# A change to a kernel

A Trainium2 kernel in raw Bass. Each change is traced through the code before it is run; then its result is given, and at the end why.

## The inputs

The reference program's inputs, by name, type and shape:

~~~text
L0_attn_x: float32 [2, 1024, 128]
L0_attn_Wq: float32 [128, 1024]
L0_attn_Wkv: float32 [128, 2048]
L0_attn_Wo: float32 [1024, 128]
L0_attn_bo: float32 [128]
L0_attn_rel_emb: float32 [32, 16]
L0_ffn_gate_w: float32 [8, 128]
L0_ffn_w1: float32 [8, 128, 256]
L0_ffn_w2: float32 [8, 256, 128]
L0_ffn_w3: float32 [8, 128, 256]
L1_attn_ln_gamma: float32 [128]
L1_attn_ln_beta: float32 [128]
L1_attn_light_qkv_w: float32 [128, 1536]
L1_attn_light_out_w: float32 [512, 128]
L1_attn_q_route_tok: float32 [128]
L1_attn_kv_route_tok: float32 [128]
L1_attn_heavy_gamma: float32 [128]
L1_attn_heavy_q_w: float32 [128, 512]
L1_attn_heavy_kv_w: float32 [8, 128, 128]
L1_attn_heavy_null_kv: float32 [2, 8, 64]
L1_attn_heavy_out_w: float32 [512, 128]
L1_attn_null_q_token: float32 [128]
L1_ffn_w_gate: float32 [352, 128]
L1_ffn_w_up: float32 [352, 128]
L1_ffn_w_down: float32 [128, 352]
~~~

## The kernel

This version passes the check below. Parts that the changes do not touch are left out, as marked.

~~~python
import math
from contextlib import ExitStack
import concourse.bass as bass
from concourse import mybir
FP32 = mybir.dt.float32
FP16 = mybir.dt.float16
I32 = mybir.dt.int32
ALU = mybir.AluOpType
ACT = mybir.ActivationFunctionType
AX = mybir.AxisListType
ds = bass.ds
P = 128
# ... lines 13 to 16 left out
BANK = 512
# ... lines 18 to 24 left out
WINDOW = 64
MASKED = -1e30
SLOTS = 128
# ... lines 28 to 41 left out
    def tensor(self, pe):
        pass
# ... lines 44 to 49 left out
class Constants(Beside):
    def __init__(self, nc, S, held, x, rel_emb, bucket_onehot):
        self.S, self.x, self.rel_emb, self.bucket_onehot = S, x, rel_emb, bucket_onehot
        sem = nc.alloc_semaphore
# ... lines 54 to 69 left out
    def gpsimd(self, pool):
# ... lines 71 to 73 left out
        pool.affine_select(out=ident[:, :], in_=ident[:, :], compare_op=ALU.not_equal, fill=1.0,
                           base=0, pattern=[[-1, P]], channel_multiplier=1).then_inc(self.ident_ready, 1)
    def tensor(self, pe):
        pe.wait_ge(self.got_emb, 32)
        for c in range(4):
            pe.matmul(self.bias_ps[:, c, :], self.emb[:, :], self.onehot[:, c * BANK:(c + 1) * BANK],
                      start=True, stop=True).then_inc(self.vec_ready, 1)
        pe.wait_ge(self.ident_ready, 1)
# ... lines 82 to 89 left out
def normalize(nc, S, name, out_T=None, gamma=None, beta=None, src=None, dst=None, beside=None):
    src = S.X if src is None else src
    dst = S.XN if dst is None else dst
    stats_done, aggregated, eps_added, rooted, inverted, normed, turned, copied = S.norm_sems
    calls, turned_calls = S.norm_calls
    S.norm_calls = (calls + 1, turned_calls + (out_T is not None))
    PER = 4
    groups = TILES // PER
    with ExitStack() as held:
# ... lines 99 to 113 left out
        def _(dve):
            def statistics(g):
# ... lines 116 to 123 left out
                dve.tensor_scalar(var[:, tiles], mv[:, tiles, 1], LN_EPS, None, ALU.add).then_inc(eps_added, 1)
            def scale(g):
                tiles = slice(PER * g, PER * g + PER)
                dve.wait_ge(rooted, groups * calls + g + 1)
                dve.reciprocal(rstd[:, tiles], std[:, tiles]).then_inc(inverted, 1)
                dve.wait_ge(inverted, groups * calls + g + 1)
                for i in range(PER * g, PER * g + PER):
                    dve.tensor_scalar(dst[:, i, :], src[:, i, :], mv[:, i, 0:1], rstd[:, i:i + 1],
                                      ALU.subtract, ALU.mult).then_inc(normed, 1)
# ... lines 133 to 139 left out
        def _(act):
# ... lines 141 to 145 left out
            if out_T is not None:
                for g in range(groups):
                    act.wait_ge(turned, TILES * turned_calls + PER * (g + 1))
                    cols = out_T[g]
                    if gamma is None:
                        act.activation(cols, ps[:, g, :], ACT.Copy).then_inc(copied, 1)
# ... lines 152 to 161 left out
def bias_attention(nc, S, Wq, Wkv, Wo, bo, gate_w):
    KB = SEQ // P
    TILE_STEPS = TPB
    UNITS = L0_PAIRS * BATCH
    STEPS = UNITS * TILE_STEPS
    LOOK, RING = 2, 3
    PER_GROUP, GROUP_RING, FLAT_RING = 2, 3, 2
# ... lines 169 to 172 left out
    PROJ, V_PARTS, OUT_PARTS = 4, 2, 2
    COPIES = PROJ + V_PARTS
    sem = nc.alloc_semaphore
# ... lines 176 to 184 left out
    with ExitStack() as held:
# ... lines 186 to 193 left out
        inv = held.enter_context(nc.sbuf_tensor("row_inv", [P, RING, 2], FP32))
# ... lines 195 to 202 left out
        out_ps = held.enter_context(nc.psum_tensor("out_ps", [P, BANK], FP32))
        proj = held.enter_context(nc.psum_tensor("proj", [P, BANK], FP32))
# ... lines 205 to 213 left out
        def _(sp):
            def load(pair):
# ... lines 216 to 219 left out
                for h in range(2):
                    sp.dma_start(table[:, parity, h, :],
                                 toeplitz_rows(S.bias_vec, 2 * pair + h)).then_inc(tables_in[parity], 16)
            def move(G):
# ... lines 224 to 226 left out
                for src in range(QUADS):
                    for dst in range(QUADS):
                        sp.dma_start(probsT1[dst * BLOCK:(dst + 1) * BLOCK, G % GROUP_RING, :, src, :],
                                     flat[src * BLOCK:(src + 1) * BLOCK, G % FLAT_RING, :, dst, :]).then_inc(moved[G % 2], 16)
# ... lines 231 to 236 left out
            for G in range(GROUPS):
                move(G)
                pair, part = divmod(G, BATCH * TILE_STEPS // PER_GROUP)
                if part == 0 and 0 < pair < L0_PAIRS - 1:
                    sp.wait_ge(biased, 2 * TILE_STEPS * BATCH * pair)
                    load(pair + 1)
        @block.tensor
        def _(pe):
            def qk(m):
                u, t = divmod(m, TILE_STEPS)
                b = u % BATCH
                if t == 0:
                    pe.wait_ge(proj_copied, COPIES * u + PROJ)
# ... lines 250 to 264 left out
            def project(u, n):
                which, half = divmod(n, 2)
                b, parity = u % BATCH, (u // BATCH) % 2
                if n == 0:
                    pe.wait_ge(weights_in[parity], 48 * (u // 4 + 1))
                if u > 0:
                    bank_free(u, n)
                if which == 1:
                    tokens = S.XT[:, b * SEQ + half * BANK:b * SEQ + (half + 1) * BANK]
                else:
                    tokens = backwards(S.XT, b * SEQ + SEQ - 1 - half * BANK, BANK)
                pe.matmul(product(u, n), W[:, parity, which, :], tokens, start=True, stop=True).then_inc(projected, 1)
            def project_v(u, part):
                b, parity = u % BATCH, (u // BATCH) % 2
                if u > 0:
                    bank_free(u, PROJ + part)
                dst = product(u, PROJ + part)
                for n in range(KB // V_PARTS):
                    lo = b * SEQ + (KB // V_PARTS * part + n) * P
                    last = pe.matmul(dst[:, n * P:(n + 1) * P], S.XT[:, lo:lo + P], W[:, parity, 2, :],
                                     start=True, stop=True)
                last.then_inc(projected, 1)
# ... lines 287 to 350 left out
        def _(dve):
            def bias_max(m, h):
# ... lines 353 to 360 left out
                dve.tensor_tensor_reduce(probs[:, m % RING, h, :], scores[:, h, :], table[:, parity, h, t * P:t * P + SEQ],
                                         -1.0, 3e38, ALU.add, ALU.min, neg_max[:, m % RING, h:h + 1]).then_inc(biased, 1)
            def invert_sum(m, h):
                dve.wait_ge(exp_done, 2 * m + h + 1)
                dve.reciprocal(inv[:, m % RING, h:h + 1], sums[:, m % RING, h:h + 1]).then_inc(sums_inverted, 1)
# ... lines 366 to 372 left out
            def store_half(n):
# ... lines 374 to 376 left out
                dve.tensor_copy(OT[:, b, hi - BANK:hi], backwards(out_ps, BANK - 1, BANK)).then_inc(half_stored, 1)
            def add_out(u, part):
# ... lines 379 to 383 left out
                dve.tensor_tensor(rows, rows, proj[:, :], ALU.add).then_inc(out_added, 1)
# ... lines 385 to 409 left out
        def _(pool):
            pool.wait_ge(bo_in, 16)
            pool.tensor_tensor(S.X[:, :, :], S.X[:, :, :], bo_rows[:, None, :].broadcast_to([P, TILES, DIM]),
                               ALU.add).then_inc(bo_added, 1)
            for m in range(STEPS):
                for h in range(2):
                    pool.wait_ge(sums_inverted, 2 * m + h + 1)
                    pool.tensor_tensor(probs[:, m % RING, h, :], probs[:, m % RING, h, :],
                                       inv[:, m % RING, h:h + 1].broadcast_to([P, SEQ]), ALU.mult).then_inc(probs_scaled, 1)
        @block.scalar
        def _(act):
            def exponent(m, h):
                act.wait_ge(biased, 2 * m + h + 1)
                if m >= RING:
                    act.wait_ge(sums_inverted, 2 * (m - RING) + h + 1)
                act.activation(probs[:, m % RING, h, :], probs[:, m % RING, h, :], ACT.Exp, bias=neg_max[:, m % RING, h:h + 1],
                               scale=-1.0, accum_out=sums[:, m % RING, h:h + 1]).then_inc(exp_done, 1)
            def copy_turned(m):
# ... lines 428 to 431 left out
                act.activation(probsT0[:, G % GROUP_RING, :, s * P:(s + 1) * P],
                               turned[:, :].rearrange("p (a b) -> p a b", b=P), ACT.Copy).then_inc(turned_copied, 1)
            def copy_projection(u, n):
                b = u % BATCH
                act.wait_ge(projected, COPIES * u + n + 1)
                if n < PROJ:
                    which, half = divmod(n, 2)
                    cols = (qT, kT)[which][:, b, half * BANK:(half + 1) * BANK]
                    act.activation(cols, product(u, n), ACT.Copy,
                                   scale=DH ** -0.5 if which == 0 else 1.0).then_inc(proj_copied, 1)
                else:
                    lo = KB // V_PARTS * (n - PROJ)
                    if n == PROJ and u >= BATCH:
                        act.wait_ge(pv_done, (u - 1) * TILE_STEPS // PER_GROUP)
                    act.activation(v[:, b, lo:lo + KB // V_PARTS, :].rearrange("p a b -> p (a b)"),
                                   product(u, n), ACT.Copy).then_inc(proj_copied, 1)
# ... lines 448 to 460 left out
def experts(nc, S, w1, w2, w3):
# ... lines 462 to 464 left out
    sem = nc.alloc_semaphore
    logits_ready = sem("logits_ready")
    chain, shifted, exped, weights_ready = sem("router_chain"), sem("router_shifted"), sem("router_exp"), sem("router_done")
# ... lines 468 to 470 left out
    with ExitStack() as held:
        logits = held.enter_context(nc.sbuf_tensor("logits", [P, TILES, EXPERTS], FP32))
        top = held.enter_context(nc.sbuf_tensor("route_max", [P, TILES], FP32))
        shift = held.enter_context(nc.sbuf_tensor("route_shift", [P, TILES, EXPERTS], FP32))
        expd = held.enter_context(nc.sbuf_tensor("route_exp", [P, TILES, EXPERTS], FP32))
        total = held.enter_context(nc.sbuf_tensor("route_sum", [P, TILES], FP32))
        inv = held.enter_context(nc.sbuf_tensor("route_inv", [P, TILES], FP32))
# ... lines 478 to 541 left out
        def _(act):
            act.wait_ge(shifted, 1)
# ... lines 544 to 557 left out
        def _(dve):
            links = [0]
            def link(ins):
                links[0] += 1
                ins.then_inc(chain, 1)
                dve.wait_ge(chain, links[0])
# ... lines 564 to 566 left out
            dve.tensor_tensor(shift[:, :, :], logits[:, :, :], top[:, :, None].broadcast_to([P, TILES, EXPERTS]),
                              ALU.subtract).then_inc(shifted, 1)
            dve.wait_ge(exped, 1)
            link(dve.tensor_reduce(total[:, :], expd[:, :, :], AX.X, ALU.add))
            link(dve.reciprocal(inv[:, :], total[:, :]))
            link(dve.tensor_tensor(prob[:, :, :], expd[:, :, :], inv[:, :, None].broadcast_to([P, TILES, EXPERTS]), ALU.mult))
# ... lines 573 to 580 left out
            link(dve.tensor_reduce(rank[:, :, :], beaten[:, :, :, :], AX.X, ALU.add))
            link(dve.scalar_tensor_tensor(weight[:, :, :], rank[:, :, :], 2.0, prob[:, :, :], ALU.is_lt, ALU.mult))
            def gate(k, j, half):
# ... lines 584 to 586 left out
                dve.tensor_tensor(hidden[:, j % 2, half, :], silu[:, half, :], hidden_ps[:, half, 1, :],
                                  ALU.mult).then_inc(gated, 1)
            def add(k, j, e):
# ... lines 590 to 592 left out
                for t in range(4):
                    i = 4 * (j % CHUNKS) + t
                    ins = dve.scalar_tensor_tensor(S.X[:, i, :], y_ps[:, j % 2, t * P:(t + 1) * P],
                                                   weight[:, i, ds(e, 1)], S.X[:, i, :], ALU.mult, ALU.add)
                ins.then_inc(added, 1)
            def steps(k0, e0, last_loop):
                for j in range(PER_LOOP):
# ... lines 600 to 602 left out
                    add(k0 + j, j, e0 + j // CHUNKS)
# ... lines 604 to 608 left out
def window_attention(nc, S):
    R = S.route
    EARLY = 4
    HP, TP = 2, 4
    PAD = WINDOW
    KW, PADDED = P + 2 * PAD, SEQ + 2 * PAD
# ... lines 615 to 617 left out
    LOOK, AHEAD, RING = 3, 2, 4
    PROJ = 4
    V_PARTS = [range(0, 2), range(2, 4), range(4, 6), range(6, VB)]
    NV = len(V_PARTS)
    sem = nc.alloc_semaphore
    projected, proj_copied = sem("l_projected"), sem("l_proj_copied")
    v_ready, v_copied, padded = sem("l_v_ready"), sem("l_v_copied"), sem("l_padded")
# ... lines 625 to 629 left out
    DESCENT = {s: EARLY + s for s in range(len(R.temps) - 1 - EARLY)}
    FIRST_CHOICE = len(DESCENT) + 1
    CHOICE = {FIRST_CHOICE + n: n for n in range(R.ROUNDS) if FIRST_CHOICE + n < STEPS}
    with ExitStack() as held:
# ... lines 634 to 642 left out
        inv = held.enter_context(nc.sbuf_tensor("l_inv", [P, RING, HP, 2], FP32))
# ... lines 644 to 646 left out
        out_ps = held.enter_context(nc.psum_tensor("l_out_ps", [P, BANK], FP32))
        sum_ps = held.enter_context(nc.psum_tensor("cd_sum_ps", [P, BANK], FP32))
        proj = held.enter_context(nc.psum_tensor("l_proj", [P, BANK], FP32))
        v_ps = held.enter_context(nc.psum_tensor("l_v_ps", [P, BANK], FP32))
        block = held.enter_context(nc.Block())
        PARTS = [(n // 2, n % 2) for n in range(PROJ)]
        FIRST_PROJ = [scores[:, 0, :], scores[:, 1, :], turned[:, 0, :], turned[:, 1, :]]
        W = S.light_qkv
# ... lines 655 to 662 stand in the diff
            sp.dma_start(S.score_dram.rearrange("r (j c) -> (r j) c", c=R.SUB), R.e[:, :]).then_inc(R.hops, 16)
            sp.wait_ge(R.hops, R.SCORE_OUT)
            sp.dma_start(R.score4[:, :], S.score_dram).then_inc(R.hops, 16)
            sp.dma_start(R.left[:, 0, :], S.score_dram).then_inc(R.hops, 16)
        @block.gpsimd
        def _(pool):
            pool.memset(masks[:, :, :], 0.0).then_inc(masks_zeroed, 1)
            for b in range(2):
# ... lines 671 to 673 left out
            pool.affine_select(out=masks[:, :, :], in_=masks[:, :, :], compare_op=ALU.is_ge, fill=MASKED, base=0,
                               pattern=[[0, 3], [1, KW]], channel_multiplier=-1).then_inc(mask_link, 1)
            pool.wait_ge(mask_link, 1)
            pool.affine_select(out=masks[:, :, :], in_=masks[:, :, :], compare_op=ALU.is_ge, fill=MASKED,
                               base=2 * WINDOW, pattern=[[0, 3], [-1, KW]], channel_multiplier=1).then_inc(mask_link, 1)
# ... lines 679 to 681 left out
            for s in range(STEPS):
# ... lines 683 to 685 left out
                pool.tensor_tensor(probs_n[:, s % RING, :, :, :].rearrange("p h t k -> p (h t) k"),
                                   probs[:, s % RING, :, :, :].rearrange("p h t k -> p (h t) k"),
                                   inv[:, s % RING, :, :].rearrange("p h t -> p (h t)")[:, :, None].broadcast_to([P, HP * 2, KW]),
                                   ALU.mult).then_inc(scaled, 1)
        @block.tensor
        def _(pe):
            def qk(s):
                u, tp = s // TP, s % TP
                b = u % BATCH
                if tp == 0:
                    pe.wait_ge(proj_copied, PROJ * (u + 1))
# ... lines 697 to 702 left out
                                         qT[h * DH:(h + 1) * DH, b, qt * P:(qt + 1) * P],
                                         kT[h * DH:(h + 1) * DH, b, qt * P:qt * P + KW], start=True, stop=True)
                last.then_inc(scores_ready, 1)
            def project(u, n):
                which, half = PARTS[n]
                pair, b = u // BATCH, u % BATCH
                if n == 0 and u == 0:
                    pe.wait_ge(R.qkv_in, 48)
# ... lines 711 to 725 stand in the diff
                pe.wait_ge(scaled, s + 1)
                if s >= 1:
                    pe.wait_ge(turned_copied, s)
                for h in range(HP):
                    for t in range(2):
                        for kb in range(2):
                            n = 2 * t + kb
                            last = pe.transpose(turned[:, h, n * P:(n + 1) * P],
                                                probs_n[:, s % RING, h, t, kb * P:(kb + 1) * P], S.ident[:, :])
                last.then_inc(turned_ready, 1)
            def pv(s):
# ... lines 737 to 739 left out
                if tp == 0:
                    pe.wait_ge(v_copied, NV * (u + 1))
                if s >= 1:
                    pe.wait_ge(stored, s)
                for t in range(2):
                    qt = 2 * tp + t
                    for kb in range(2):
                        for h in range(HP):
                            last = pe.matmul(out_ps[h * DH:(h + 1) * DH, t * P:(t + 1) * P],
                                             v[:, b, qt + kb, h * DH:(h + 1) * DH], probsT[:, s % 2, h, t, kb, :],
                                             start=kb == 0, stop=kb == 1)
                last.then_inc(pv_done, 1)
            def sum_exponentials(n):
                pe.wait_ge(R.expd, n + 1)
                pe.matmul(sum_ps[:, 0:1], R.same_row[:, :], R.part[:, :], start=True, stop=True).then_inc(R.summed, 1)
# ... lines 755 to 782 stand in the diff
        @block.vector
        def _(dve):
            def mask_max(s):
                tp = s % TP
                dve.wait_ge(scores_ready, s + 1)
                if s >= RING:
                    dve.wait_ge(exp_done, s - RING + 1)
                dve.nop(nofuse=True)
                for h in range(HP):
                    for t in range(2):
                        qt = 2 * tp + t
                        m = 1 if qt == 0 else 2 if qt == TPB - 1 else 0
                        ins = dve.tensor_tensor_reduce(neg[:, s % RING, h, t, :], scores[:, h, t * KW:(t + 1) * KW],
                                                       masks[:, m, :], -1.0, 3e38, ALU.add, ALU.min,
                                                       neg_max[:, s % RING, h, t:t + 1])
                ins.then_inc(masked, 1)
            def invert(s):
# ... lines 800 to 802 left out
                dve.reciprocal(inv[:, s % RING, :, :], sums[:, s % RING, :, :]).then_inc(inverted, 1)
            def store(s):
                u, tp = s // TP, s % TP
                pair, b = u // BATCH, u % BATCH
                dve.wait_ge(pv_done, s + 1)
                cols = b * SEQ + tp * 2 * P
                dve.tensor_copy(S.OTL[:, pair, cols:cols + 2 * P], out_ps[:, 0:2 * P]).then_inc(stored, 1)
            links = [0]
            def link(ins):
                links[0] += 1
                ins.then_inc(R.chain, 1)
                dve.wait_ge(R.chain, links[0])
# ... lines 815 to 836 stand in the diff
                dve.nop(nofuse=True)
                dve.match_replace(R.left[:, (n + 1) % 2, :], R.best8[:, :], R.left[:, n % 2, :], -1.0).then_inc(R.chosen8, 1)
                dve.wait_ge(R.chosen8, 2 * n + 2)
                dve.nop(nofuse=True)
            start_descent()
            for n in range(EARLY):
                descend(n)
            dve.wait_ge(masks_ready, 2)
            for s in range(LOOK):
                mask_max(s)
            for s in range(AHEAD):
                invert(s)
            for s in range(STEPS):
                if s in DESCENT:
                    descend(DESCENT[s])
                if s + LOOK < STEPS:
                    mask_max(s + LOOK)
# ... lines 854 to 857 left out
                if s + AHEAD < STEPS:
                    invert(s + AHEAD)
# ... lines 860 to 863 left out
        def _(act):
            def exponent(s):
                act.wait_ge(masked, s + 1)
                if s >= RING:
                    act.wait_ge(scaled, s - RING + 1)
                    act.wait_ge(inverted, s - RING + 1)
                for h in range(HP):
                    for t in range(2):
                        ins = act.activation(probs[:, s % RING, h, t, :], neg[:, s % RING, h, t, :], ACT.Exp,
                                             bias=neg_max[:, s % RING, h, t:t + 1], scale=-1.0,
                                             accum_out=sums[:, s % RING, h, t:t + 1])
                ins.then_inc(exp_done, 1)
            def copy_turned(s):
# ... lines 877 to 879 left out
                act.activation(probsT[:, s % 2, :, :, :, :].rearrange("p h t a b -> p (h t a b)"),
                               turned[:, :, :].rearrange("p h n -> p (h n)"), ACT.Copy).then_inc(turned_copied, 1)
            def copy_projection(u, n):
                which, half = PARTS[n]
                b = u % BATCH
                act.wait_ge(projected, PROJ * u + n + 1)
                lo = half * BANK
                if which == 0:
                    ins = act.activation(qT[:, b, lo:lo + BANK], product(u, n), ACT.Copy, scale=DH ** -0.5)
                else:
                    ins = act.activation(kT[:, b, PAD + lo:PAD + lo + BANK], product(u, n), ACT.Copy)
                ins.then_inc(proj_copied, 1)
            def copy_v(u, part):
# ... lines 893 to 924 stand in the diff
                    copy_projection((PROJ + s + LOOK) // PROJ, (s + LOOK) % PROJ)
                if u + 1 < UNITS:
                    copy_v(u + 1, tp)
class Combine(Beside):
    def __init__(self, nc, S, held):
        self.S = S
        self.out_ready, self.added = nc.alloc_semaphore("c_out_ready"), nc.alloc_semaphore("c_added")
        self.ps = held.enter_context(nc.psum_tensor("c_ps", [P, 4, BANK], FP32))
    def tensor(self, pe):
        for i in range(TILES):
            b, t = i // TPB, i % TPB
            pe.matmul(self.ps[:, i // 4, (i % 4) * P:(i % 4 + 1) * P], self.S.slotT[:, b, t * P:(t + 1) * P],
                      self.S.heavy[:, b, :], start=True, stop=True).then_inc(self.out_ready, 1)
    def before_group(self, dve, g):
        dve.wait_ge(self.out_ready, 4 * g + 4)
        rows = self.S.X[:, 4 * g:4 * g + 4, :].rearrange("p a b -> p (a b)")
        dve.tensor_tensor(rows, rows, self.ps[:, g, :], ALU.add).then_inc(self.added, 1)
        dve.wait_ge(self.added, g + 1)
class Route:
    ROWS, SUB = 4, 32
    ROUNDS = SLOTS // 8
    LOGK = math.log(SLOTS * 9.0 / 8.0)
    S_OUT, S_IN, SCORE_OUT, SCORE_IN, RANK_OUT, RANK_IN = 16, 48, 64, 96, 112, 144
    def __init__(self, nc, held):
        cur, self.temps = 4.0, []
        for _ in range(20):
            self.temps.append(max(cur, 0.03))
            cur = max(cur * 0.7, 0.03)
        self.temps.append(cur)
        sem = nc.alloc_semaphore
# ... lines 955 to 991 stand in the diff
        sem = nc.alloc_semaphore
        self.tok_in, self.s_ready, self.s_copied = sem("tok_in"), sem("s_ready"), sem("s_copied")
        self.blocks_ready, self.blocks_copied = sem("blocks_ready"), sem("blocks_copied")
        self.own_link, self.gb_in = sem("own_link"), sem("ln_gb_in")
        self.toks = held.enter_context(nc.sbuf_tensor("toks", [P, 2], FP32))
        self.s_rows = held.enter_context(nc.sbuf_tensor("s_rows", [2, TOKENS], FP32))
        self.s_ps = held.enter_context(nc.psum_tensor("s_ps", [2, 3, BANK], FP32))
        self.blocks_ps = held.enter_context(nc.psum_tensor("blocks_ps", [P, BANK], FP32))
    def sync(self, sp):
        R, S, a = self.S.route, self.S, self.a
# ... lines 1002 to 1013 left out
        sp.dma_start(R.s[:, :], S.s_dram.rearrange("r (j c) -> (r j) c", c=R.SUB)).then_inc(R.hops, 16)
        sp.dma_start(R.s4[:, :], S.s_dram.rearrange("r (b n) -> (r b) n", b=BATCH)).then_inc(R.hops, 16)
    def gpsimd(self, pool):
        R = self.S.route
        for b in range(BATCH):
            for side in (0, SEQ + WINDOW):
                pool.memset(self.S.XLT[:, b, side:side + WINDOW], 0.0).then_inc(R.edges_zeroed, 1)
        pool.memset(R.own4[:, :], 1.0).then_inc(self.own_link, 1)
        pool.wait_ge(self.own_link, 1)
        pool.affine_select(out=R.own4[:, :], in_=R.own4[:, :], compare_op=ALU.is_ge, fill=0.0, base=0,
                           pattern=[[1, P]], channel_multiplier=-R.SUB).then_inc(self.own_link, 1)
        pool.wait_ge(self.own_link, 2)
        pool.affine_select(out=R.own4[:, :], in_=R.own4[:, :], compare_op=ALU.is_ge, fill=0.0, base=R.SUB - 1,
                           pattern=[[-1, P]], channel_multiplier=R.SUB).then_inc(R.own_ready, 1)
    def tensor(self, pe):
        R, S = self.S.route, self.S
        pe.wait_ge(self.tok_in, 32)
        for c in range(4):
            if c == 3:
                pe.wait_ge(self.s_copied, 1)
            pe.matmul(self.s_ps[:, c % 3, :], self.toks[:, :], S.XT[:, c * BANK:(c + 1) * BANK],
                      start=True, stop=True).then_inc(self.s_ready, 1)
        pe.wait_ge(R.own_ready, 1)
        pe.matmul(self.blocks_ps[:, 0:P], R.own4[:, :], R.own4[:, :], start=True, stop=True).then_inc(self.blocks_ready, 1)
    def vector(self, dve):
        R = self.S.route
# ... lines 1040 to 1046 left out
def route_slots(nc, S, a):
    R = S.route
    ROWS = R.ROWS
    sem = nc.alloc_semaphore
    hops, chain, iota_ready, ranked = R.hops, sem("slots_chain"), sem("iota_ready"), sem("ranked")
# ... lines 1052 to 1054 left out
    with ExitStack() as held:
# ... lines 1056 to 1067 left out
        light_ps = held.enter_context(nc.psum_tensor("light_ps", [P, TILES // 4, BANK], FP32))
# ... lines 1069 to 1083 left out
        def _(pool):
            pool.memset(ones4[:, :], 1.0).then_inc(iota_ready, 1)
            pool.iota(number[:, :], pattern=[[1, SLOTS]], base=1, channel_multiplier=0,
                      allow_small_or_imprecise_dtypes=True).then_inc(iota_ready, 1)
            pool.iota(slot_of_p[:, :], pattern=[[1, 1]], base=1, channel_multiplier=1,
                      allow_small_or_imprecise_dtypes=True).then_inc(iota_ready, 1)
            pool.wait_ge(null_in, 16)
            pool.affine_select(out=null_rows[:, :, :], in_=null_row[:, None, :].broadcast_to([ROWS, BATCH, DIM]),
                               compare_op=ALU.is_equal, fill=0.0, base=0, pattern=[[-1, BATCH], [0, DIM]],
                               channel_multiplier=1).then_inc(null_ready, 1)
        @block.tensor
        def _(pe):
            def project_light(g):
                for i in range(4 * g, 4 * g + 4):
                    b, t = i // TPB, i % TPB
                    dst = light_ps[:, g, (i % 4) * P:(i % 4 + 1) * P]
                    for pair in range(L1_PAIRS):
                        pe.matmul(dst, S.OTL[:, pair, i * P:(i + 1) * P], R.light_wo[:, pair, :], start=pair == 0,
# ... lines 1102 to 1117 left out
        def _(dve):
            links = [0]
            def link(ins):
                links[0] += 1
                ins.then_inc(chain, 1)
                dve.wait_ge(chain, links[0])
# ... lines 1124 to 1128 left out
            dve.tensor_tensor(slot4[:, :], place[:, :], chosen[:, :], ALU.mult).then_inc(ranked, 1)
            dve.tensor_tensor(gain[:, 1, :], R.score4[:, :], gain[:, 0, :], ALU.add).then_inc(ranked, 1)
# ... lines 1131 to 1138 left out
            def add_light(g):
                dve.wait_ge(light_ready, g + 1)
                rows = S.X[:, 4 * g:4 * g + 4, :].rearrange("p a b -> p (a b)")
                dve.tensor_tensor(rows, rows, light_ps[:, g, :], ALU.add).then_inc(light_added, 1)
# ... lines 1143 to 1149 left out
def routed_attention(nc, S, a):
    ROWS, KEYS = 4, SLOTS + 1
# ... lines 1152 to 1154 left out
    sem = nc.alloc_semaphore
    w_in, picked, picked_copied = sem("h_in"), sem("h_picked"), sem("h_picked_copied")
    kvw_turned, kvw_copied, chain, nv_ready = sem("kvw_turned"), sem("kvw_copied"), sem("h_chain"), sem("null_v_ready")
# ... lines 1158 to 1163 left out
    with ExitStack() as held:
# ... lines 1165 to 1186 left out
        top = held.enter_context(nc.sbuf_tensor("h_top", [P, L1_HEADS], FP32))
# ... lines 1188 to 1190 left out
        inv = held.enter_context(nc.sbuf_tensor("h_inv", [P, L1_HEADS], FP32))
# ... lines 1192 to 1310 left out
        def _(act):
            act.wait_ge(kvw_turned, 1)
            for half in range(2):
                act.activation(kvwT[:, 4 * half:4 * half + 4, :].rearrange("p a b -> p (a b)"), ps[:, 4 + half, :],
                               ACT.Copy).then_inc(kvw_copied, 1)
# ... lines 1316 to 1320 left out
            for b in range(BATCH):
                act.wait_ge(qk_turned, b + 1)
                act.activation(qT[:, b, :, :].rearrange("p a b -> p (a b)"), ps[:, 3, :], ACT.Copy).then_inc(qk_copied, 1)
                act.activation(kT[:, b, :, 0:SLOTS], ps[:, 4, :].rearrange("p (a b) -> p a b", b=P),
                               ACT.Copy).then_inc(qk_copied, 1)
# ... lines 1326 to 1330 left out
            def copy_probs(b):
# ... lines 1332 to 1334 left out
                for n in range(2):
                    act.activation(pT[:, 4 * n:4 * n + 4, :].rearrange("p a b -> p (a b)"), ps[:, 5 + n, :],
                                   ACT.Copy).then_inc(p_copied, 1)
                act.activation(p_nullT[:, :], ps[0:L1_HEADS, 7, 0:P], ACT.Copy).then_inc(p_copied, 1)
            def copy_output(b):
# ... lines 1340 to 1342 left out
                act.activation(o[:, :], ps[:, OUT_BANK[b], :], ACT.Copy).then_inc(o_copied, 1)
            def copy_turned_output(b):
# ... lines 1345 to 1347 left out
                act.activation(oT[:, :, :].rearrange("p a b -> p (a b)"), ps[:, OUT_T_BANK[b], :], ACT.Copy).then_inc(o_turned_copied, 1)
# ... lines 1349 to 1357 left out
        def _(dve):
            links = [0]
            def link(ins):
                links[0] += 1
                ins.then_inc(chain, 1)
                dve.wait_ge(chain, links[0])
# ... lines 1364 to 1369 left out
            dve.tensor_reduce(ssq[:, :], sq[:, :, :], AX.X, ALU.add).then_inc(squared, 1)
# ... lines 1371 to 1373 left out
            for row in range(ROWS):
                dve.tensor_scalar(xs[:, row, :], got[:, row, 0:DIM], rnorm[:, row:row + 1], DIM ** 0.5,
                                  ALU.mult, ALU.mult).then_inc(normed, 1)
# ... lines 1377 to 1408 left out
            for b in range(BATCH):
# ... lines 1410 to 1424 left out
                dve.tensor_tensor(pr[:, :, :], ex[:, :, :], inv[:, :, None].broadcast_to([P, L1_HEADS, KEYS]),
                                  ALU.mult).then_inc(p_ready, 1)
            for b in range(BATCH):
                dve.wait_ge(y_ready, b + 1)
                dve.tensor_scalar(S.heavy[:, b, :], ps[:, Y_BANK[b], 0:DIM], got[:, b, DIM + 2 * ROPE:DIM + 2 * ROPE + 1], None,
                                  ALU.mult).then_inc(y_done, 1)
def fp4_scale_and_round(dve, link, first_wait, work, src):
    top, inv, y, expo, scale, magic, rounded = work
    shape = [src.shape[0], src.shape[1], 16]
    link(dve.tensor_reduce(top, src, AX.X, ALU.max, apply_absolute_value=True))
# ... lines 1435 to 1442 left out
class Fp4Weights:
# ... lines 1444 to 1449 left out
        sem = nc.alloc_semaphore
        self.loaded, self.chain, self.rounded, self.unshifted, self.done = (
            sem("fw_in"), sem("fw_chain"), sem("fw_rounded"), sem("fw_unshifted"), sem("fw_done"))
# ... lines 1453 to 1462 left out
    def jobs(self):
        for j, (raw, out) in enumerate(((self.gate_up_raw[:, :, :, :].rearrange("p a b c -> p (a b c)"),
# ... lines 1465 to 1467 left out
            y, expo, magic, value = [w[0:rows, n, 0:cols].rearrange("p (b n) -> p b n", n=16)
# ... lines 1469 to 1475 left out
    def vector(self, dve):
        links = [0]
        def link(ins):
            links[0] += 1
            ins.then_inc(self.chain, 1)
            dve.wait_ge(self.chain, links[0])
        dve.wait_ge(self.loaded, 48)
        for raw, out, rows, cols, work in self.jobs():
            fp4_scale_and_round(dve, link, lambda: None, work, raw.rearrange("p (b n) -> p b n", n=16)).then_inc(self.rounded, 1)
    def gpsimd(self, pool):
        for j, (raw, out, rows, cols, work) in enumerate(self.jobs()):
            scales, shift, value = work[4:]
            pool.wait_ge(self.rounded, j + 1)
            pool.tensor_tensor(value, value, shift, ALU.subtract).then_inc(self.unshifted, 1)
            pool.wait_ge(self.unshifted, j + 1)
            pool.tensor_tensor(out.rearrange("p (b n) -> p b n", n=16), value,
                               scales[:, :, None].broadcast_to([rows, cols // 16, 16]), ALU.mult).then_inc(self.done, 1)
def fp4_ffn(nc, S, out):
# ... lines 1494 to 1504 left out
    sem = nc.alloc_semaphore
    chain, rounded_ready, unshifted, rounded_done = sem("f_chain"), sem("f_rounded"), sem("f_unshifted"), sem("f_job_done")
# ... lines 1507 to 1509 left out
    with ExitStack() as held:
# ... lines 1511 to 1515 left out
        magic = held.enter_context(nc.sbuf_tensor("f_magic", [P, 2, COLS], FP32))
# ... lines 1517 to 1530 left out
        def work(rows, cols, ring):
# ... lines 1532 to 1657 left out
        def _(pool):
            def finish(j, rows, cols, ring, dst):
                top, inv, y, expo, scales, shift, value = work(rows, cols, ring)
# ... lines 1661 to 1677 left out
        def _(dve):
            def begin(j, rows, cols, ring, src):
                step = [0]
                def link(ins):
                    step[0] += 1
                    ins.then_inc(chain, 1)
                    dve.wait_ge(chain, LINKS * j + step[0])
# ... lines 1685 to 1694 left out
            def add(g, ring):
# ... lines 1696 to 1719 left out
        S.fp4_weights = Fp4Weights(nc, kept, a["L1_ffn_w_gate"], a["L1_ffn_w_up"], a["L1_ffn_w_down"])
# ... lines 1721 to 1728 left out
        S.XN = S.src[:, :, 0:DIM]
        normalize(nc, S, "ln2", chunks(S.XT))
        S.route = Route(nc, held)
        with (nc.sbuf_tensor("XLT", [P, BATCH, SEQ + 2 * WINDOW], FP32) as S.XLT,
              nc.sbuf_tensor("light_qkv", [P, 3 * L1_HEADS * DH], FP32) as S.light_qkv):
# ... lines 1734 to 1742 left out
        S.XN = S.XT[:, :].rearrange("p (i d) -> p i d", d=DIM)
        normalize(nc, S, "ln3", beside=lambda stack: Combine(nc, S, stack))
def program(nc, a, out):
    S = Shared()
    S.X = nc.alloc_sbuf_tensor("X", [P, TILES, DIM], FP32)
    S.XT = nc.alloc_sbuf_tensor("XT", [P, TOKENS], FP32)
    S.ident = nc.alloc_sbuf_tensor("ident", [P, P], FP32)
    S.gateT = nc.alloc_sbuf_tensor("gateT", [P, EXPERTS], FP32)
    S.wo_in, S.gate_in = nc.alloc_semaphore("wo_in"), nc.alloc_semaphore("gate_in")
    S.s_dram = nc.dram_tensor("s_dram", [2, TOKENS], FP32, kind="Internal").ap()
    S.score_dram = nc.dram_tensor("score_dram", [4, SEQ], FP32, kind="Internal").ap()
    S.rank_dram = nc.dram_tensor("rank_dram", [4, SEQ], FP32, kind="Internal").ap()
    S.bias_vec = nc.dram_tensor("bias_vec", [L0_HEADS, 2 * SEQ], FP32, kind="Internal").ap()
    S.norm_sems = [nc.alloc_semaphore(f"norm_{n}") for n in
                   ("stats", "aggregated", "eps_added", "rooted", "inverted", "normed", "turned", "copied")]
    S.norm_calls = (0, 0)
# ... lines 1759 to 1782 left out
~~~

## The check

Each version is built for the chip and then run in the instruction-level simulator with its race detector on. The run must end, and the outputs must be finite and agree with the reference within bounds. A version can fail by a data race, a semaphore race, a deadlock, NaN or inf, wrong values, a read of memory that it has not written, or a refusal by the build. The simulator fills memory that was never written with NaN and refuses most reads of bytes that still belong to an earlier tile.

## Change 1, to the kernel above

~~~diff
--- before.py
+++ after.py
@@ -655,8 +655,11 @@
         def weights(which, pair):
             lo = which * L1_HEADS * DH + pair * P
             return W[:, lo:lo + P]
+        FIRST_V = [v_ps, proj, out_ps, v_ps]
         def product(u, n):
             return FIRST_PROJ[n] if u == 0 else proj[:, :]
+        def v_product(u, part):
+            return FIRST_V[part] if u == 0 else v_ps
         @block.sync
         def _(sp):
             sp.wait_ge(R.scored, 1)
@@ -711,15 +714,19 @@
                     pe.wait_ge(R.edges_zeroed, 2 * BATCH)
                 if u > 0:
                     pe.wait_ge(proj_copied, PROJ * u + n)
+                if u == 1 and n == 0:
+                    pe.wait_ge(v_copied, 2)
                 lo = PAD + half * BANK
                 pe.matmul(product(u, n), weights(which, pair), S.XLT[:, b, lo:lo + BANK],
                           start=True, stop=True).then_inc(projected, 1)
             def project_v(u, part):
                 pair, b = u // BATCH, u % BATCH
-                if NV * u + part > 0:
+                if u > 0:
                     pe.wait_ge(v_copied, NV * u + part)
+                elif part == NV - 1:
+                    pe.wait_ge(v_copied, 1)
                 for n, kb in enumerate(V_PARTS[part]):
-                    last = pe.matmul(v_ps[:, n * P:(n + 1) * P], S.XLT[:, b, kb * P:(kb + 1) * P], weights(2, pair),
+                    last = pe.matmul(v_product(u, part)[:, n * P:(n + 1) * P], S.XLT[:, b, kb * P:(kb + 1) * P], weights(2, pair),
                                      start=True, stop=True)
                 last.then_inc(v_ready, 1)
             def turn_probs(s):
@@ -755,28 +762,33 @@
             pe.wait_ge(padded, 4)
             pe.wait_ge(R.max_reduced, 1)
             pe.matmul(sum_ps[:, 0:1], R.own4[:, :], R.smax4[:, :], start=True, stop=True).then_inc(R.max_spread, 1)
-            pe.wait_ge(R.chain, 2)
-            for n in range(PROJ):
+            pe.wait_ge(R.chain, 1)
+            project(0, 0)
+            sum_exponentials(0)
+            for n in range(1, 3):
                 project(0, n)
-                if n % 2 == 1:
-                    sum_exponentials(n // 2)
-            for part in range(NV):
+            sum_exponentials(1)
+            project(0, 3)
+            for part in range(2):
                 project_v(0, part)
-                if part % 2 == 1:
-                    sum_exponentials(2 + part // 2)
-            for n in range(LOOK):
-                project(1, n)
+            sum_exponentials(2)
+            for part in range(2, NV):
+                project_v(0, part)
+            project(1, 0)
+            sum_exponentials(3)
             for s in range(LOOK):
                 qk(s)
+                if s + 1 < LOOK:
+                    project(1, s + 1)
             for s in range(STEPS):
                 u, tp = s // TP, s % TP
+                if s in DESCENT:
+                    sum_exponentials(DESCENT[s])
                 turn_probs(s)
                 if PROJ + s + LOOK < PROJ * UNITS:
                     project((PROJ + s + LOOK) // PROJ, (s + LOOK) % PROJ)
                 if u + 1 < UNITS:
                     project_v(u + 1, tp)
-                if s in DESCENT:
-                    sum_exponentials(DESCENT[s])
                 if s + LOOK < STEPS:
                     qk(s + LOOK)
                 pv(s)
@@ -815,22 +827,23 @@
             def start_descent():
                 dve.wait_ge(R.hops, R.S_IN)
                 dve.tensor_reduce(R.smax4[:, :], R.s4[:, :], AX.X, ALU.max).then_inc(R.max_reduced, 1)
-                link(dve.memset(R.m[:, :], 0.0))
+                dve.memset(R.c[:, :], -R.temps[0] * R.LOGK)
                 dve.memset(R.w[:, :], 0.0).then_inc(R.shifted, 1)
                 dve.wait_ge(R.max_spread, 1)
                 link(dve.tensor_copy(R.smax[:, :], sum_ps[:, 0:1]))
             def descend(n):
-                temp = R.temps[n]
-                dve.tensor_scalar(R.c[:, :], R.m[:, :], -1.0, temp * R.LOGK, ALU.mult, ALU.add)
-                dve.wait_ge(R.summed, n + 1)
-                add_scaled_log(dve, link, R.log, R.a[:, :], sum_ps[:, 0:1], -temp, R.c[:, :])
+                dve.wait_ge(R.logged, n + 1)
+                if n > 0:
+                    dve.wait_ge(R.chain, links[0])
+                link(dve.scalar_tensor_tensor(R.neg_a[:, :], R.log[:, :], R.temps[n], R.c[:, :], ALU.mult, ALU.add))
                 if n + 2 < len(R.temps):
-                    dve.tensor_scalar(R.relu[:, :], R.s[:, :], R.a[:, :], 0.0, ALU.add, ALU.max)
-                    link(dve.scalar_tensor_tensor(R.m[:, :], R.a[:, :], -1.0, R.smax[:, :], ALU.mult, ALU.min))
-                    dve.scalar_tensor_tensor(R.w[:, :], R.s[:, :], R.m[:, :], R.relu[:, :], ALU.subtract,
-                                             ALU.subtract).then_inc(R.shifted, 1)
+                    link(dve.tensor_scalar(R.m[:, :], R.neg_a[:, :], R.smax[:, :], None, ALU.min))
+                    dve.tensor_scalar(R.w[:, :], R.s[:, :], R.neg_a[:, :], R.m[:, :], ALU.min,
+                                      ALU.subtract).then_inc(R.shifted, 1)
+                    dve.tensor_scalar(R.c[:, :], R.m[:, :], -R.temps[n + 1] * R.LOGK, None, ALU.add).then_inc(R.chain, 1)
+                    links[0] += 1
                 else:
-                    dve.tensor_scalar(R.w[:, :], R.s[:, :], R.a[:, :], 0.0, ALU.add, ALU.min).then_inc(R.shifted, 1)
+                    dve.tensor_scalar(R.w[:, :], R.s[:, :], R.neg_a[:, :], 0.0, ALU.subtract, ALU.min).then_inc(R.shifted, 1)
             def choose8(n):
                 dve.max(R.best8[:, :], R.left[:, n % 2, :]).then_inc(R.chosen8, 1)
                 dve.wait_ge(R.chosen8, 2 * n + 1)
@@ -893,32 +906,42 @@
                 act.wait_ge(v_ready, NV * u + part + 1)
                 kbs = V_PARTS[part]
                 act.activation(v[:, u % BATCH, kbs[0]:kbs[-1] + 1, :].rearrange("p a b -> p (a b)"),
-                               v_ps[:, 0:len(kbs) * P], ACT.Copy).then_inc(v_copied, 1)
+                               v_product(u, part)[:, 0:len(kbs) * P], ACT.Copy).then_inc(v_copied, 1)
             def exponentials(n):
                 act.wait_ge(R.shifted, n + 1)
                 if n + 1 < len(R.temps):
                     act.activation(R.e[:, :], R.w[:, :], ACT.Exp, scale=1.0 / R.temps[n], accum_out=R.part[:, :]).then_inc(R.expd, 1)
                 else:
                     act.activation(R.e[:, :], R.w[:, :], ACT.Exp, scale=1.0 / R.temps[n]).then_inc(R.scored, 1)
+            def logarithm(n):
+                act.wait_ge(R.summed, n + 1)
+                act.activation(R.log[:, :], sum_ps[:, 0:1], ACT.Ln).then_inc(R.logged, 1)
+            exponentials(0)
             for n in range(PROJ):
+                copy_projection(0, n)
                 if n % 2 == 0:
-                    exponentials(n // 2)
-                copy_projection(0, n)
-            for part in range(NV):
-                if part % 2 == 0:
-                    exponentials(2 + part // 2)
+                    logarithm(n // 2)
+                else:
+                    exponentials(n // 2 + 1)
+            for part in range(2):
                 copy_v(0, part)
-            for n in range(LOOK):
+            logarithm(2)
+            copy_v(0, 2)
+            exponentials(3)
+            copy_v(0, 3)
+            copy_projection(1, 0)
+            logarithm(3)
+            for n in range(1, LOOK):
                 copy_projection(1, n)
-            for s in range(AHEAD):
-                exponent(s)
+                exponent(n - 1)
+            exponentials(EARLY)
             for s in range(STEPS):
                 u, tp = s // TP, s % TP
                 if s in DESCENT:
-                    exponentials(DESCENT[s])
-                elif s == len(DESCENT):
-                    exponentials(len(R.temps) - 1)
+                    logarithm(DESCENT[s])
                 copy_turned(s)
+                if s in DESCENT:
+                    exponentials(DESCENT[s] + 1)
                 if s + AHEAD < STEPS:
                     exponent(s + AHEAD)
                 if PROJ + s + LOOK < PROJ * UNITS:
@@ -955,37 +978,21 @@
         self.hops, self.chain = sem("route_hops"), sem("route_chain")
         self.own_ready, self.max_reduced, self.max_spread = sem("own4_ready"), sem("row_max"), sem("row_max_spread")
         self.shifted, self.expd, self.summed, self.scored = sem("cd_shifted"), sem("cd_exp"), sem("cd_summed"), sem("cd_scored")
+        self.logged = sem("cd_logged")
         self.chosen8 = sem("route_chosen8")
         def tensor(name, *shape):
             return held.enter_context(nc.sbuf_tensor(name, list(shape), FP32))
         self.s4, self.s = tensor("s4", self.ROWS, SEQ), tensor("s128", P, self.SUB)
         self.own4, self.same_row = tensor("own4", self.ROWS, P), tensor("same_row", P, P)
         self.smax4, self.smax = tensor("smax4", self.ROWS, 1), tensor("smax", P, 1)
-        self.a, self.m, self.c = tensor("cd_a", P, 1), tensor("cd_m", P, 1), tensor("cd_c", P, 1)
-        self.relu, self.w, self.e = tensor("cd_relu", P, self.SUB), tensor("cd_w", P, self.SUB), tensor("cd_e", P, self.SUB)
-        self.part, self.log = tensor("cd_part", P, 1), tensor("cd_log", P, 8)
+        self.neg_a, self.m, self.c = tensor("cd_neg_a", P, 1), tensor("cd_m", P, 1), tensor("cd_c", P, 1)
+        self.w, self.e = tensor("cd_w", P, self.SUB), tensor("cd_e", P, self.SUB)
+        self.part, self.log = tensor("cd_part", P, 1), tensor("cd_log", P, 1)
         self.score4, self.left = tensor("score4", self.ROWS, SEQ), tensor("left4", self.ROWS, 2, SEQ)
         self.best8 = tensor("best8", self.ROWS, 8)
         self.light_wo, self.wo_in = tensor("light_wo", P, L1_PAIRS, DIM), sem("light_wo_in")
         self.qkv_in = sem("light_qkv_in")
         self.edges_zeroed = sem("light_edges_zeroed")
-def add_scaled_log(dve, link, work, dst, value, factor, base):
-    k, m, above, below, v, v2, series = [work[:, n:n + 1] for n in range(7)]
-    bits = value.bitcast(I32)
-    link(dve.tensor_scalar(m.bitcast(I32), bits, 0x007FFFFF, 0x3F800000, ALU.bitwise_and, ALU.bitwise_or))
-    dve.tensor_scalar(above, m, math.sqrt(2.0), None, ALU.add)
-    link(dve.tensor_scalar(below, m, math.sqrt(2.0), 2.0 * factor, ALU.subtract, ALU.mult))
-    link(dve.reciprocal(m, above))
-    dve.tensor_scalar(k.bitcast(I32), bits, 23, None, ALU.logical_shift_right)
-    link(dve.tensor_tensor(v, below, m, ALU.mult))
-    dve.tensor_scalar(k, k.bitcast(I32), -126.5, factor * math.log(2.0), ALU.add, ALU.mult)
-    link(dve.tensor_tensor(v2, v, v, ALU.mult))
-    unit = (2.0 * factor) ** 2
-    dve.tensor_tensor(k, k, base, ALU.add)
-    link(dve.tensor_scalar(series, v2, 1.0 / (9.0 * unit ** 4), 1.0 / (7.0 * unit ** 3), ALU.mult, ALU.add))
-    for n in (5, 3, 1):
-        link(dve.tensor_scalar(series, series, v2, 1.0 / (n * unit ** ((n - 1) // 2)), ALU.mult, ALU.add))
-    link(dve.scalar_tensor_tensor(dst, series, v, k, ALU.mult, ALU.add))
 class RouteScores(Beside):
     def __init__(self, nc, S, a, gb, held):
         self.S, self.a, self.gb = S, a, gb
~~~

### Trace

1. Hunks in order.
 - FIRST_V and v_product: unit 0's V parts go to v_ps, proj, out_ps, v_ps.
 - PE project and project_v: the v_copied waits change.
 - PE prologue and loop: sum_exponentials moves, and `R.chain, 2` becomes `R.chain, 1`.
 - DVE: start_descent and descend are rewritten over neg_a, m, c, w.
 - ACT: copy_v uses v_product; logarithm(n) is new and reads sum_ps, writes R.log and increments logged; the prologue and loop are reordered.
 - Route: logged is added, a and relu are dropped, log shrinks to [P,1], and add_scaled_log is removed.

2. V banks, unit 0. Part 0 writes v_ps, part 1 proj, part 2 out_ps: the first use of each in this block. Does part 3 overwrite v_ps before part 0 is read? `elif part == NV - 1: pe.wait_ge(v_copied, 1)` holds it until copy_v(0,0) is done. Part 3 has blocks 6 to 8 if VB is 9 (PADDED = 1152), which is 384 columns inside one 512-column bank.

3. Reuse of proj. project(1,0) writes proj while copy_v(0,1) may still be reading it. It waits for proj_copied 4 and for `v_copied, 2`; v_copied comes only from ACT, whose queue is strict FIFO by the Trainium skill's PSUM page, so 2 means parts 0 and 1 are copied. out_ps is next written by pv(0), behind v_copied 4. project_v(1,0) also needs 4. Closed.

4. Scores and turned as FIRST_PROJ. qk(0) waits for proj_copied 4, so both score banks have been read. turn_probs(0) comes after that on PE, with the turned banks read too.

5. sum_ps. Its first content is the row maximum, copied by `link(dve.tensor_copy(R.smax...))`. The memset of m no longer increments chain, so that copy is chain 1 and PE's wait of 1 is exact. Can sum n+1 overwrite before log n has read? sum(n+1) needs expd n+2, which needs shifted n+2 from descend(n), which waits for logged n+1. That increment is on the Ln activation itself, so the read is complete.

6. Other scalar buffers.
 - R.part: exponentials(n+1) rewrites it after shifted n+2, hence after summed n+1.
 - R.log: logarithm(n) needs shifted n+1, posted after descend(n-1)'s linked read of log.
 - R.w: descend(n) writes it after logged n+1, hence after expd n+1, so ACT's read is finished. Three orderings hold.

7. DVE-local hazards. The memset of c has no increment; is it complete when descend(0) reads c? Two later DVE operations and a completed wait on chain 1 follow it in the strict FIFO queue. In descend(0), neg_a is link 2, m is link 3, then w posts shifted, and the c update increments chain to 4 with links set to 4. descend(1) waits for chain 4 before reading c. w reads neg_a and m, both waited for. For descend(19), `n + 2 < 21` is false; chain is 1 + 19·3 = 58 before it and 59 after. Only w follows, reading the linked neg_a.

8. Arithmetic. Old: a = temp·LOGK − m − temp·log, so −a = temp·log + (m − temp·LOGK), which is the new neg_a with c = m − temp·LOGK. For n=0, m is 0 and c is −temps[0]·LOGK, as memset. Old m = min(−a, smax), as now. Old w = s − m − max(s+a,0) = min(s,−a) − m, as now. The last w is min(s − neg_a, 0), equal to min(s+a, 0). The next c uses temps[n+1], which matches descend(n+1). Is Ln ever given zero? m is the row's largest min(s,−a), so one term is exp(0) and the sum is at least 1. The old series also computed ln; rounding differs slightly.

9. Prologue, could the three engines block?
 - PE: project(0,0), sum 0. ACT: exp 0, copy 0, log 0, copy 1, exp 1. PE's projects 1 and 2 precede sum 1, so copy 1 is fed and exp 1 gives expd 2.
 - ACT: copy 2, log 1, copy 3, exp 2. PE: project 3 and V parts 0 and 1 before sum 2. ACT copies V 0 and 1, then log 2.
 - PE: V parts 2 and 3, project(1,0), sum 3. ACT: V 2, exp 3, which frees sum 3; then V 3, copy(1,0), log 3.
 No cycle up to logged 4.

10. LOOK part. PE: qk(0), project(1,1) (proj_copied 5), qk(1), project(1,2) (6), qk(2). ACT: copy(1,1), exponent(0), copy(1,2), exponent(1), exp 4. DVE has passed descend(3) and runs mask_max 0 to 2. exponent(0) needs masked 1, fed by qk(0). exp 4 needs shifted 5, which descend(3) has posted. The waits in lines 697 to 702 are not visible; even a masked wait per qk is met.

11. Main loop. s=0: PE sum 4 needs expd 5, done in the prologue. ACT log 4 frees DVE descend(4). turn_probs(0) needs scaled 1, fed by invert(0) before the loop. ACT copy_turned(0), then exp 5 (shifted 6), then exponent(2), copy(1,3), copy_v(1,0). s=1: sum 5 finds expd 6 from the previous trip. Middle s=7: sum 11 needs expd 12, posted on trip 6 after copy_turned(6); trip 6 of PE needs nothing from trip 7. Last s=15: log 19, descend(19) gives shifted 21, and exp 20 takes the `scored` branch. DESCENT has 16 entries, 0 to 15, so the removed `elif` loses nothing. FIRST_CHOICE stays 17. Whether store sits in lines 854 to 863 in a different order is not visible, but the DVE loop is unchanged there.

12. Legality. Ln appears in the Trainium skill's ScalarE function list, and ScalarE may read fp32 PSUM. The DVE pointer scalars are [P,1] fp32 in SBUF. Semaphores rise by one; the total cannot be formed. Users of R.a, R.relu or add_scaled_log in omitted lines cannot be seen, and no printed line has one.

13. Weighing. No fault followed. The riskiest new access is project(1,0) into proj after a V part, closed by `pe.wait_ge(v_copied, 2)`; next is the ACT read of sum_ps, closed by the logged, shifted, expd chain. What remains is small: Ln rounding and omitted lines. The forecast is a pass.

Verdict before the run: it passes the check (chance of passing: 88 in 100).

### Result

The version passed the check. It also gave the right result on a Trainium2 chip.

## Why change 1 passed

A near version failed with a data race:

~~~text
PsumBankConflict: PSUM bank conflict (core 0): PE WRITE(l_v_ps) and the earlier Activation READ(l_v_ps) both use PSUM bank 7, partitions 0-31, and nothing orders them: the earlier instruction is Activation instruction #588 and engine PE is only synchronized with Activation instructions through #587.
Prior Instruction I-12545 : ACT Activation wait:S[l_v_ready]>=2 out=[dt.float32@l_v_set+256:[[2304, 128], [1, 256]]] in=[dt.float32@l_v_ps_set:[[512, 128], [1, 256]], 0, 1, 0] func=ActivationFunctionType.Copy  update:S[l_v_copied]++1
[cut]
~~~

From that version to this one:

~~~diff
--- before.py
+++ after.py
@@ -907,5 +907,5 @@
                 kbs = V_PARTS[part]
                 act.activation(v[:, u % BATCH, kbs[0]:kbs[-1] + 1, :].rearrange("p a b -> p (a b)"),
-                               v_ps[:, 0:len(kbs) * P], ACT.Copy).then_inc(v_copied, 1)
+                               v_product(u, part)[:, 0:len(kbs) * P], ACT.Copy).then_inc(v_copied, 1)
             def exponentials(n):
                 act.wait_ge(R.shifted, n + 1)
~~~

Unit 0's four V parts go through three banks: `FIRST_V = [v_ps, proj, out_ps, v_ps]`. Only part 3 reuses `v_ps`, and PE holds it back with `elif part == NV - 1: pe.wait_ge(v_copied, 1)`. One copy is enough only if copy 0 alone reads `v_ps` before part 3 is written. The line that makes this true is the read in `copy_v`, `v_product(u, part)[:, 0:len(kbs) * P]`: part 1 is read from `proj` and part 2 from `out_ps`.

The near version wrote the parts to different banks but still read `v_ps[:, 0:len(kbs) * P]` for each. Its message names an Activation read of `l_v_ps_set` that waits for `l_v_ready` 2 and writes `l_v_set+256`. That is part 1, whose blocks begin at 2 (2·128 = 256). PE was synchronized only through #587 and the read is #588, so the PE write to `l_v_ps` is unordered with it; that write is likely part 3. That read would also have taken the wrong part's data; no run shows those values.

The deciding rule comes from the message and the Trainium skill's PSUM page: two engines on one bank and quadrant must be ordered. The wait value follows from the code.

The trace in hindsight. The forecast was right. Steps 2 and 3 decided it: `v_copied` 1 frees `v_ps` for part 3, and `v_copied` 2 frees `proj` for `project(1, 0)`. Both rest on the reads in `copy_v` following the writes, which step 1 listed but no later step tested as a pairing; the near version breaks exactly there. The recount holds: chain 58 before `descend(19)` and 59 after, shifted 21, expd 12 for sum 11, 384 columns in part 3. Steps 10 and 11 left waits and the place of `store` in omitted lines open, and step 12 left open other users of the removed names; the pass settles these doubts for the build and simulator, and the chip gave the right result.

To carry over. When a change spreads a PSUM product over several banks and relaxes the producer's wait, check that every consumer reads through the same bank map, then recount which copies the relaxed wait value covers.
